# A change to a kernel

A Trainium2 kernel in Tile. Each change is traced through the code before it is run; then its result is given, and at the end why.

## The inputs

The reference program's inputs, by name, type and shape:

~~~text
L0_attn_a_x: float32 [2, 2048, 256]
L0_attn_a_gamma: float32 [256]
L0_attn_a_w_qkva: float32 [768, 256]
L0_attn_b_W_q: float32 [256, 1024]
L0_attn_b_W_k: float32 [256, 1024]
L0_attn_b_W_v: float32 [256, 1024]
L0_attn_b_W_o: float32 [1024, 256]
L0_ffn_W1: float32 [1024, 256]
L0_ffn_b1: float32 [1024]
L0_ffn_W2: float32 [256, 1024]
L0_ffn_b2: float32 [256]
~~~

## The kernel

This version passes the check below. Parts that the changes do not touch are left out, as marked.

~~~python
from contextlib import ExitStack
import concourse.bass as bass
import concourse.tile as tile
from concourse import mybir
from concourse.masks import make_identity, make_upper_triangular
from concourse._compat import with_exitstack
FP = mybir.dt.float32
AF = mybir.ActivationFunctionType
ALU = mybir.AluOpType
AX = mybir.AxisListType
P = 128
B, T, D = 2, 2048, 256
ND = D // P
FF = 4 * D
NF = FF // P
H, DK = 16, 64
NPR = H * DK // P
NCH = B * T // P
CPB = T // P
BC = 4
BT = BC * P
NBLK = T // BT
CH = 64
SQ = 32
NQ = P // SQ
HF, HB, HD, HK = NF // 2, BT // 2, D // 2, H * DK // 2
LN_EPS = 1e-5
RMS_EPS = 1e-12
# ... lines 29 to 44 left out
):
    nc = tc.nc
    xf = x.rearrange("b t d -> (b t) d")
    of = out.rearrange("b t d -> (b t) d")
    const = ctx.enter_context(tc.tile_pool(name="const", bufs=1))
    psum_pool = ctx.enter_context(tc.tile_pool(name="psum", bufs=1, space=bass.MemoryType.PSUM))
    rings = {"ps": list(range(8))}
    def bank(shape, name, tag="ps"):
        ring = rings[tag]
        ring.append(ring.pop(0))
        return psum_pool.tile(shape, FP, tag=f"bank{ring[-1]}", bufs=1, name=name)
    def three_rings():
        order = rings["ps"]
        rings.update(ps=order[:4], uT=order[4:6], oT=order[6:])
    x_sb = const.tile([P, NCH, D], FP, name="x_sb")
    b1_sb = const.tile([P, NF], FP, name="b1_sb")
    b2_sb = const.tile([P, D], FP, name="b2_sb")
    wq = const.tile([P, ND, H * DK], FP, tag="wq", name="wq")
    wk = const.tile([P, ND, H * DK], FP, tag="wk", name="wk")
    wv = const.tile([P, ND, H * DK], FP, tag="wv", name="wv")
    wo = const.tile([P, NPR, D], FP, name="wo")
    ident = const.tile([P, P], FP, name="ident")
    mask2 = const.tile([P, CH], FP, name="mask2")
    mhalf = const.tile([P, BC], FP, name="mhalf")
    wq_t = const.tile([P, 3, HK], FP, tag="wq_t", name="wq_t")
    wk_t = const.tile([P, 3, HK], FP, tag="wk_t", name="wk_t")
    wv_t = const.tile([P, 3, HK], FP, tag="wv_t", name="wv_t")
    norm_pool = ctx.enter_context(tc.tile_pool(name="norm", bufs=2))
    front_ctx = ctx.enter_context(ExitStack())
    early = front_ctx.enter_context(tc.tile_pool(name="early", bufs=1))
    wqkva = early.tile([P, ND, 3 * D], FP, name="wqkva")
    gam = early.tile([P, ND], FP, name="gam")
    w1 = early.tile([P, ND, FF], FP, name="w1")
    w2 = early.tile([P, NF, D], FP, name="w2")
    w1_s = early.tile([P, 3, HF * P], FP, name="w1_s")
    w2_t3 = early.tile([P, 3, HF, HD], FP, name="w2_t3")
    blocks = [b * CPB + k * BC for k in range(NBLK) for b in range(B)]
    def rows(ap, g0, n):
        return ap[g0 * P : (g0 + n) * P, :].rearrange("(c p) d -> p c d", p=P)
# ... lines 84 to 87 left out
    for part in (2, 1, 0):
# ... lines 89 to 95 left out
    for g0 in blocks[3:]:
# ... lines 97 to 100 left out
    mask = early.tile([P, P], FP, name="mask")
# ... lines 102 to 109 left out
    ones = early.tile([P, P], FP, name="ones")
# ... lines 111 to 114 left out
    def chunks(g0, n=BC):
        return list(range(g0, g0 + n))
    def norm_stats(pool, cs, rms=False, bias=False, between=None):
        n, g0 = len(cs), cs[0]
        st = pool.tile([P, BC, 6], FP, tag="st", name=f"st{g0}")
        mv = pool.tile([P, BC, 2], FP, tag="mv", name=f"mv{g0}")
        rs = pool.tile([P, BC], FP, tag="rs", name=f"rs{g0}")
        for c, g in enumerate(cs):
            nc.vector.bn_stats(st[:, c, :], x_sb[:, g, :])
            nc.vector.bn_aggr(mv[:, c, :], st[:, c, :])
            if between and c == n // 2 - 1:
                between()
        mean, var = mv[:, :n, 0], mv[:, :n, 1]
        r = rs[:, :n]
        if rms:
            nc.vector.tensor_scalar(r, var, LN_EPS, RMS_EPS * RMS_EPS / D, ALU.add, ALU.mult)
            nc.vector.tensor_tensor(r, r, var, ALU.max)
        else:
            nc.gpsimd.tensor_scalar_add(r, var, LN_EPS)
        nc.gpsimd.tensor_tensor(r, r, mhalf[:, :n], ALU.pow)
        nb = None
        if bias:
            nb = pool.tile([P, BC], FP, tag="nb", name=f"nb{g0}")
            nc.gpsimd.tensor_tensor(nb[:, :n], mean, r, ALU.mult)
            nc.gpsimd.tensor_scalar_mul(nb[:, :n], nb[:, :n], -1.0)
        return mv, rs, nb
    def norm_rows(pool, cs, stats, xn=None, **kw):
        mv, rs, nb = stats
        if xn is None:
            xn = pool.tile([P, len(cs), D], FP, tag="xn", name=f"xn{cs[0]}", **kw)
        for c, g in enumerate(cs):
            if nb is None:
                nc.vector.tensor_scalar(
                    xn[:, c, :], x_sb[:, g, :], mv[:, c, 0:1], rs[:, c : c + 1],
                    ALU.subtract, ALU.mult,
                )
            else:
# ... lines 152 to 154 left out
                )
        return xn
    def norm_turned(pool, cs, xn, rms=False, xnT=None, **kw):
        n, g0 = len(cs), cs[0]
        if xnT is None:
            xnT = pool.tile([P, ND, n * P], FP, tag="xnT", name=f"xnT{g0}", **kw)
        if not rms and ND * n * P <= 512:
            pt = bank([P, ND, n * P], f"pt{g0}")
            for d in range(ND):
                for c in range(n):
                    nc.tensor.transpose(
                        pt[:, d, c * P : (c + 1) * P], xn[:, c, d * P : (d + 1) * P], ident
                    )
            nc.scalar.copy(xnT, pt)
            return xnT
        xn = xn if isinstance(xn, list) else [xn]
        m = n // len(xn)
        for d in range(ND):
            pt = bank([P, n * P], f"pt{g0}_{d}")
            for c in range(n):
                nc.tensor.transpose(
                    pt[:, c * P : (c + 1) * P], xn[c // m][:, c % m, d * P : (d + 1) * P], ident
                )
            if rms:
                nc.scalar.activation(xnT[:, d, :], pt, AF.Copy, scale=gam[:, d : d + 1])
            else:
                nc.scalar.copy(xnT[:, d, :], pt)
        return xnT
    dram = ctx.enter_context(tc.tile_pool(name="dram", bufs=1, space=bass.MemoryType.DRAM))
    def squares_out(pool, nm, srcs, bufs):
        n = sum(src.shape[2] for src in srcs)
        sq = pool.tile([P, NQ, SQ, n], FP, tag="sq", bufs=bufs, name=f"sq{nm}")
        at = 0
        for src in srcs:
            to = sq[:, :, :, at : at + src.shape[2]].rearrange("p b j q -> p b q j")
            nc.vector.transpose(to, src)
            at += src.shape[2]
        dr = dram.tile([NQ, SQ, NQ, SQ * n], FP, tag=f"dsq{n}", bufs=6, name=f"dsq{nm}")
        nc.sync.dma_start(out=dr.rearrange("a i b c -> (a i) b c"), in_=sq.rearrange("p b j q -> p b (j q)"))
        return dr
    def squares_in(pool, nm, dr, bufs, tag="raw"):
        n = dr.shape[3] // SQ
        raw = pool.tile([P, P, n], FP, tag=tag, bufs=bufs, name=f"raw{nm}")
        for b in range(NQ):
            nc.sync.dma_start(
                out=raw[b * SQ : (b + 1) * SQ].rearrange("i (a j) q -> i a (j q)", a=NQ),
                in_=dr[:, :, b, :].rearrange("a i c -> i a c"),
            )
        return raw
    def norm_squares(pool, cs, xns, bufs, tag="raw", into=None):
        srcs = [xn.rearrange("t c (d b i) -> t b (c d) i", d=ND, b=NQ) for xn in xns]
        dr = squares_out(pool, f"xn{cs[0]}", srcs, bufs)
        return squares_in(pool, f"xn{cs[0]}", dr, into or bufs, tag)
    def norm_end(raw, xnT):
        nc.scalar.copy(
            xnT.rearrange("p d (c t) -> p d c t", t=P), raw.rearrange("p t (c d) -> p d c t", d=ND)
        )
        return xnT
    def ternary_sum(pool, w, name, on_vector):
        wf = w.rearrange("p c e -> p (c e)")
        n = wf.shape[1] // D
        part = pool.tile([P, n], FP, tag="part", name=f"part_{name}")
        if on_vector:
            nc.vector.tensor_reduce(
                part, wf.rearrange("p (a e) -> p a e", e=D), AX.X, ALU.add, apply_absolute_value=True
            )
            return part
        for k in range(n):
            size = pool.tile([P, D], FP, tag="abs", name=f"abs_{name}{k}")
            nc.scalar.activation(size, wf[:, k * D : (k + 1) * D], AF.Abs, accum_out=part[:, k : k + 1])
        return part
    def ternary_total(pool, part, name):
        tot = pool.tile([P, 1], FP, tag="tot", name=f"tot_{name}")
        nc.vector.tensor_reduce(tot, part, AX.X, ALU.add)
        return tot
    def ternary_scale(pool, w, tot, name):
        n = w.shape[1] * w.shape[2]
        pm = bank([P, 1], f"pm_{name}")
        nc.tensor.matmul(pm, lhsT=ones, rhs=tot, start=True, stop=True)
        hs = pool.tile([P, 1], FP, tag="hs", name=f"hs_{name}")
        nc.vector.tensor_scalar(hs, pm, 1.0 / (P * n), 1e-8, ALU.mult, ALU.max)
        nc.vector.tensor_scalar_mul(hs, hs, 0.5)
        nhs = pool.tile([P, 1], FP, tag="nhs", name=f"nhs_{name}")
        nc.vector.tensor_scalar_mul(nhs, hs, -1.0)
        return hs, nhs
    def ternary_part(pool, w, scale, part, name):
        hs, nhs = scale
        n = w.shape[1] * w.shape[2] // 4
        wf = w.rearrange("p c e -> p (c e)")[:, part * n : (part + 1) * n]
        t = pool.tile([P, n], FP, tag="t", name=f"t_{name}{part}")
        nc.vector.scalar_tensor_tensor(t, wf, hs, wf, ALU.is_gt, ALU.subtract)
        nc.vector.scalar_tensor_tensor(t, wf, nhs, t, ALU.is_lt, ALU.subtract)
        nc.gpsimd.tensor_tensor(wf, wf, t, ALU.subtract)
    def scan_part(pool, g0, n, xnT, e, last, between=None):
        nt = n * P
        ps = []
        for part in (2, 1, 0):
            pq = bank([P, BT], f"pq{g0}_{e}_{part}")
            col = part * D + e * P
            for d in range(ND):
                nc.tensor.matmul(
                    pq[:, :nt], lhsT=wqkva[:, d, col : col + P], rhs=xnT[:, d, :],
                    start=(d == 0), stop=(d == ND - 1),
                )
            ps.append(pq[:, :nt])
            if part == 2 and between:
                between()
        pa, pkv, pq = ps
        a = pool.tile([P, BT], FP, tag="a", name=f"a{g0}_{e}")
        nc.scalar.activation(a[:, :nt], pa, AF.Sigmoid)
        sc = pool.tile([P, BT], FP, tag="sc", name=f"sc{g0}_{e}")
        nc.vector.tensor_tensor_scan(sc[:, :nt], a[:, :nt], pkv, last.get(e, 0.0), ALU.mult, ALU.add)
        end = pool.tile([P, 1], FP, tag="end", bufs=6, name=f"end{g0}_{e}")
        nc.gpsimd.tensor_copy(end, sc[:, nt - 1 : nt])
        last[e] = end
        y = pool.tile([P, BT], FP, tag="y", name=f"y{g0}_{e}")
        nc.vector.tensor_tensor(y[:, :nt], sc[:, :nt], pq, ALU.mult)
        return y
    def scan_add(g0, n, ys):
        for e, y in enumerate(ys):
            py = bank([P, BC, P], f"py{g0}_{e}")
            for c in range(n):
                nc.tensor.transpose(py[:, c, :], y[:, c * P : (c + 1) * P], ident)
            xs = x_sb[:, g0 : g0 + n, e * P : (e + 1) * P]
            nc.vector.tensor_tensor(xs, xs, py[:, :n, :], ALU.add)
    def ffn_weights_in():
        lo, hi = slice(0, HF * P), slice(HF * P, FF)
        A11, A12, A21, A22 = w1[:, 0, lo], w1[:, 1, lo], w1[:, 0, hi], w1[:, 1, hi]
        S1, S2, S3, S4 = w1_s[:, 0, :], w1_s[:, 1, :], A21, w1_s[:, 2, :]
        nc.gpsimd.tensor_tensor(S1, A21, A22, ALU.add)
        nc.gpsimd.tensor_tensor(S2, S1, A11, ALU.subtract)
        nc.gpsimd.tensor_tensor(S3, A11, A21, ALU.subtract)
        nc.gpsimd.tensor_tensor(S4, A12, S2, ALU.subtract)
    def ffn_weights_out(first):
        lo, hi = slice(0, HF), slice(HF, NF)
        l, r = slice(0, HD), slice(HD, D)
        B11, B12, B21, B22 = w2[:, lo, l], w2[:, lo, r], w2[:, hi, l], w2[:, hi, r]
        T1, T2, T3, T4 = w2_t3[:, 0], w2_t3[:, 1], B12, w2_t3[:, 2]
        if first:
            nc.gpsimd.tensor_tensor(T1, B12, B11, ALU.subtract)
        else:
            nc.gpsimd.tensor_tensor(T2, B22, T1, ALU.subtract)
            nc.gpsimd.tensor_tensor(T3, B22, B12, ALU.subtract)
            nc.gpsimd.tensor_tensor(T4, B21, T2, ALU.subtract)
    kept = {}
    def ffn_weights_away():
        for nm, w in (("w1", w1), ("w1_s", w1_s), ("w2", w2), ("w2_t3", w2_t3)):
            kept[nm] = dram.tile(w.shape, FP, tag=f"d{nm}", name=f"d{nm}")
            nc.sync.dma_start(out=kept[nm], in_=w)
    def ffn_weights_back(w):
        for nm, t in w.items():
            flat = "p c e -> p (c e)" if len(t.shape) == 3 else "p c f e -> p (c f e)"
            t, k = t.rearrange(flat), kept[nm].rearrange(flat)
            for c in range(0, t.shape[1], 2 * D):
                nc.scalar.dma_start(out=t[:, c : c + 2 * D], in_=k[:, c : c + 2 * D])
                yield
    def weights_kv(w, t):
        l, r = slice(0, HK), slice(HK, H * DK)
        B11, B12, B21, B22 = w[:, 0, l], w[:, 0, r], w[:, 1, l], w[:, 1, r]
        T1, T2, T3, T4 = t[:, 0, :], t[:, 1, :], B12, t[:, 2, :]
        nc.gpsimd.tensor_tensor(T1, B12, B11, ALU.subtract)
        nc.gpsimd.tensor_tensor(T2, B22, T1, ALU.subtract)
        nc.gpsimd.tensor_tensor(T3, B22, B12, ALU.subtract)
        nc.gpsimd.tensor_tensor(T4, B21, T2, ALU.subtract)
    def ffn_rows(pool, g0, xnT, ts=None):
        if ts is None:
            t = pool.tile([P, 4, HB], FP, tag="xT", bufs=1, name=f"xT{g0}")
            ts = [t[:, i, :] for i in range(4)]
        l, r = slice(0, HB), slice(HB, BT)
        B11, B12, B21, B22 = xnT[:, 0, l], xnT[:, 0, r], xnT[:, 1, l], xnT[:, 1, r]
        T1, T2, T3, T4 = ts
        nc.gpsimd.tensor_tensor(T1, B12, B11, ALU.subtract)
        nc.gpsimd.tensor_tensor(T2, B22, T1, ALU.subtract)
        nc.gpsimd.tensor_tensor(T3, B22, B12, ALU.subtract)
        nc.gpsimd.tensor_tensor(T4, B21, T2, ALU.subtract)
        return xnT, ts
    def ffn_in(g0, rhs, hT, tags=("ps", "ps", "ps"), apart=False):
        xnT, (T1, T2, T3, T4) = rhs
        l, r = slice(0, HB), slice(HB, BT)
        lo, hi = slice(0, HF * P), slice(HF * P, FF)
        A11, A12, S3, A22 = w1[:, 0, lo], w1[:, 1, lo], w1[:, 0, hi], w1[:, 1, hi]
        S1, S2, S4 = w1_s[:, 0, :], w1_s[:, 1, :], w1_s[:, 2, :]
        B11, B21, B22 = xnT[:, 0, l], xnT[:, 1, l], xnT[:, 1, r]
        X, Y, Z = {}, {}, {}
        def product(at, a, name, tag, A, Bm):
            new = a not in at
            if new:
                at[a] = bank([P, 2, HB], f"h{name}{g0}_{a}", tag)
            for j in range(2):
                f = 2 * a + j
                nc.tensor.matmul(
                    at[a][:, j, :], lhsT=A[:, f * P : (f + 1) * P], rhs=Bm,
                    start=(new and j == 0), stop=True, skip_group_check=True,
                )
        def C(i, k, a):
            return hT[a + (2 if i == 2 else 0)][:, :, l if k == 1 else r]
        def gelu(i, k, a, src=None):
            for j in range(2):
                f = 2 * a + j + (HF if i == 2 else 0)
                out = C(i, k, a)[:, j, :]
                nc.scalar.activation(
                    out, out if src is None else src[:, j, :], AF.Gelu, bias=b1_sb[:, f : f + 1]
                )
        def p1(a):
            product(X, a, "x", tags[0], A11, B11)
            nc.scalar.copy(C(1, 1, a), X[a])
            if apart:
                nc.vector.tensor_tensor(C(1, 1, a), C(1, 1, a), Y[a], ALU.add)
        def p2(a):
            product(Y, a, "y", tags[1], A12, B21)
            if apart:
                return
            nc.vector.tensor_tensor(C(1, 1, a), C(1, 1, a), Y[a], ALU.add)
            if a == 1:
                gelu(1, 1, 0)
        def p6(a):
            product(X, a, "x", tags[0], S2, T2)
            nc.scalar.copy(C(1, 2, a), X[a])
            if apart:
                gelu(1, 1, a)
            elif a == 0:
                gelu(1, 1, 1)
        def p5(a):
            product(Z, a, "z", tags[2], S1, T1)
            nc.vector.tensor_copy(C(2, 2, a), Z[a])
        def p7(a):
            product(X, a, "x", tags[0], S3, T3)
            nc.vector.tensor_tensor(C(2, 2, a), C(2, 2, a), X[a], ALU.add)
            gelu(2, 2, a)
        def p3(a):
            product(Z, a, "z", tags[2], S4, B22)
            nc.vector.tensor_tensor(C(1, 2, a), C(1, 2, a), Z[a], ALU.add)
            if a == 1 or apart:
                gelu(1, 2, a)
        def p4(a):
            product(X, a, "x", tags[0], A22, T4)
            if a == 0 and not apart:
                gelu(1, 2, a)
            gelu(2, 1, a, X[a])
# ... lines 394 to 400 left out
        for p, a in order:
            p(a)
            yield
    def ffn_out(sums, g0, hT, store=False, tags=("ps", "ps", "ps")):
        l, r = slice(0, HB), slice(HB, BT)
        A11, A12 = [h[:, :, l] for h in hT[:2]], [h[:, :, l] for h in hT[2:]]
        A21, A22 = [h[:, :, r] for h in hT[:2]], [h[:, :, r] for h in hT[2:]]
        cl, cr = slice(0, HD), slice(HD, D)
        lo, hi = slice(0, HF), slice(HF, NF)
        B11, B21, B22, T3 = w2[:, lo, cl], w2[:, hi, cl], w2[:, hi, cr], w2[:, lo, cr]
        T1, T2, T4 = (w2_t3[:, i] for i in range(3))
        banks = {}
        def combine(out, a, b, op):
            for h in range(2):
                nc.vector.tensor_tensor(out[h], a[h], b[h], op)
        def product(name, tag, A, Bm, i, k):
            new = name not in banks
            if new:
                banks[name] = bank([P, 2, HD], f"o{name}{g0}", tag)
            for c in range(2):
                for f in range(HF):
                    nc.tensor.matmul(
                        banks[name][:, c, :], lhsT=A[f // 2][:, f % 2, c * P : (c + 1) * P], rhs=Bm[:, f, :],
                        start=(new and c == 0 and f == 0), stop=(f == HF - 1), skip_group_check=True,
                    )
            g = g0 + 2 * (i - 1)
            xs = x_sb[:, g : g + 2, cl if k == 1 else cr]
            nc.vector.tensor_tensor(xs, xs, banks[name], ALU.add)
        def room():
            t = next(sums)
            return [t[:, :2, :], t[:, 2:, :]]
        S1, S2 = room(), room()
        combine(S1, A21, A22, ALU.add)
        combine(S2, S1, A11, ALU.subtract)
        yield
        product("x", tags[0], A11, B11, 1, 1)
        S3, S4 = room(), room()
        combine(S3, A11, A21, ALU.subtract)
        combine(S4, A12, S2, ALU.subtract)
        yield
        product("z", tags[2], S1, T1, 2, 2)
        yield
        product("x", tags[0], S2, T2, 1, 2)
        yield
        product("y", tags[1], A12, B21, 1, 1)
        yield
        product("x", tags[0], S3, T3, 2, 2)
        yield
        product("z", tags[2], S4, B22, 1, 2)
        if store:
            nc.sync.dma_start(out=rows(of, g0, 2), in_=x_sb[:, g0 : g0 + 2, :])
        yield
        product("x", tags[0], A22, T4, 2, 1)
        if store:
            nc.sync.dma_start(out=rows(of, g0 + 2, 2), in_=x_sb[:, g0 + 2 : g0 + 4, :])
    def hidden_sums(pool, g0):
        t = pool.tile([P, 4, HF, HB], FP, tag="hS", bufs=1, name=f"hS{g0}")
        return (t[:, i] for i in range(4))
    def ffn_bias(g0):
        xs = x_sb[:, g0 : g0 + BC, :]
        nc.gpsimd.tensor_tensor(xs, xs, b2_sb.unsqueeze(1).to_broadcast([P, BC, D]), ALU.add)
    def hidden(pool, g0):
        t = pool.tile([P, NF, BT], FP, tag="hT", bufs=1, name=f"hT{g0}")
        return [t[:, 2 * i : 2 * i + 2, :] for i in range(NF // 2)]
    def run(steps, n=None):
        for _ in steps if n is None else zip(range(n), steps):
            pass
    def front(scan_pool, ffn_pool, tern_pool, then, later):
        last = [{} for _ in range(B)]
        units = [(blocks[0], 2), (blocks[0] + 2, 2)] + [(g0, BC) for g0 in blocks[1:]]
        st, xn, xnT, ys, fst, fn = {}, {}, {}, {}, {}, {}
        def s_(u, bias=True, between=None):
            g0, n = units[u]
            st[u] = norm_stats(scan_pool, chunks(g0, n), rms=True, bias=bias, between=between)
        def r_(u):
            xn[u] = norm_rows(scan_pool, chunks(*units[u]), st.pop(u))
        def t_(u):
            xnT[u] = norm_turned(scan_pool, chunks(*units[u]), xn.pop(u), rms=True)
        def q_(u, e, between=None):
            g0, n = units[u]
            ys.setdefault(u, []).append(scan_part(scan_pool, g0, n, xnT[u], e, last[g0 // CPB], between))
        def a_(u):
            scan_add(*units[u], ys.pop(u))
        def fs_(i):
            fst[i] = norm_stats(ffn_pool, chunks(blocks[i]), bias=True)
        def fr_(i):
            fn[i] = norm_rows(ffn_pool, chunks(blocks[i]), fst.pop(i), bufs=1)
        def ft_(i):
            fn[i] = norm_turned(ffn_pool, chunks(blocks[i]), fn[i], bufs=1)
        def fw_(i):
            fn[i] = ffn_rows(ffn_pool, blocks[i], fn[i])
        def tern(w, scale, part):
            ternary_part(tern_pool, w, scale, part, "w1" if w is w1 else "w2")
        scales = {}
        def quarters_1():
            scales[1] = ternary_scale(tern_pool, w1, tot1, "w1")
            tern(w1, scales[1], 0)
            tern(w1, scales[1], 1)
        def quarters_2():
            scales[2] = ternary_scale(tern_pool, w2, tot2, "w2")
            tern(w2, scales[2], 0)
        s_(0, bias=False)
        r_(0)
        s_(1, bias=False)
        r_(1)
        t_(0)
        q_(0, 0)
        s_(2)
        t_(1)
        q_(0, 1)
        tot1 = ternary_total(tern_pool, ternary_sum(tern_pool, w1, "w1", True), "w1")
        r_(2)
        q_(1, 0)
        s_(3)
        a_(0)
        t_(2)
        q_(1, 1)
        r_(3)
        q_(2, 0, quarters_1)
        sum2 = ternary_sum(tern_pool, w2, "w2", False)
        s_(4)
        a_(1)
        tern(w1, scales[1], 2)
        t_(3)
        q_(2, 1)
        r_(4)
        tern(w1, scales[1], 3)
        ffn_weights_in()
        tot2 = ternary_total(tern_pool, sum2, "w2")
        q_(3, 0)
        fs_(0)
        a_(2)
        t_(4)
        q_(3, 1, quarters_2)
        fr_(0)
        tern(w2, scales[2], 1)
        q_(4, 0)
        fs_(1)
        a_(3)
        tern(w2, scales[2], 2)
        ft_(0)
        q_(4, 1)
        fw_(0)
        tern(w2, scales[2], 3)
        for i in range(len(blocks)):
            u = i + 4
            g0 = blocks[i]
            hT = hidden(ffn_pool, g0)
            if i > 2 and i - 3 < len(later):
                later[i - 3]()
            if i == 2:
                ffn_weights_away()
            steps = ffn_in(g0, fn.pop(i), hT)
            run(steps, 4)
            if i == 0:
                ffn_weights_out(True)
                ffn_weights_out(False)
            elif i + 1 == len(blocks):
                then[0]()
            def middle():
                run(steps, 3)
                if u < len(units):
                    a_(u)
            def outputs():
                run(steps, 2)
                if i + 1 < len(blocks):
                    fr_(i + 1)
                else:
                    then[1]()
                if i > 0 and u + 1 < len(units):
                    r_(u + 1)
                run(steps, 2)
            def rest():
                nonlocal steps
                middle()
                run(steps)
                steps = ffn_out(hidden_sums(ffn_pool, g0), g0, hT)
                outputs()
            if i == 0:
                s_(5, between=rest)
            else:
                rest()
            run(steps, 1)
            if i + 1 < len(blocks):
                ft_(i + 1)
                fw_(i + 1)
                ffn_bias(blocks[i + 1])
                if i == 0:
                    r_(5)
                elif i == 1:
                    ffn_bias(blocks[0])
            else:
                then[2]()
            run(steps, 2)
            if u + 1 < len(units):
                t_(u + 1)
            run(steps)
            if u + 1 < len(units):
                q_(u + 1, 0)
            if i + 2 < len(blocks):
                fs_(i + 2)
            if u + 2 < len(units):
                s_(u + 2)
            if u + 1 < len(units):
                q_(u + 1, 1)
    def attention(keep, pool, state, last):
        halves = [slice(0, CH), slice(CH, P)]
        def feats(h, p):
            return slice(p * P + h * DK, p * P + (h + 1) * DK)
        steps = [(b, n) for n in range(CPB) for b in range(B)]
        d = [dict() for _ in steps]
        before = {}
        act, dve = nc.scalar.copy, nc.vector.tensor_copy
        def pair_sums(n):
            x = pairs[n]
            S = pool.tile([P, 4, P], FP, tag="S", bufs=1, name=f"S{n}")
            l, r = slice(0, P), slice(P, 2 * P)
            x11, x12, x21, x22 = x[:, 0, l], x[:, 1, l], x[:, 0, r], x[:, 1, r]
            for o, a, b_, op in (
                (S[:, 0, :], x21, x22, ALU.add), (S[:, 1, :], S[:, 0, :], x11, ALU.subtract),
                (S[:, 2, :], x11, x21, ALU.subtract), (S[:, 3, :], x12, S[:, 1, :], ALU.subtract),
            ):
                nc.gpsimd.tensor_tensor(o, a, b_, op)
            pairs[n] = x, S
        class Seven:
            def __init__(self, n, nm, tag):
                x, S = pairs[n]
                self.n, self.nm, self.tag = n, nm, tag
                l, r = slice(0, P), slice(P, 2 * P)
                lo, hi = slice(0, HK), slice(HK, 2 * HK)
                w, c = {"qT": (wq, wq_t), "kN": (wk, wk_t), "vN": (wv, wv_t)}[nm]
                self.A = {
                    1: x[:, 0, l], 2: x[:, 1, l], 4: x[:, 1, r],
                    3: S[:, 3, :], 5: S[:, 0, :], 6: S[:, 1, :], 7: S[:, 2, :],
                }
                self.B = {
                    1: w[:, 0, lo], 7: w[:, 0, hi], 2: w[:, 1, lo], 3: w[:, 1, hi],
                    4: c[:, 2, :], 5: c[:, 0, :], 6: c[:, 1, :],
                }
            def take(self):
                shape = [P, NPR, P] if self.nm == "qT" else [P, H * DK]
                bufs = 3 if self.nm == "kN" else 4
                o = [keep.tile(shape, FP, tag=self.nm, bufs=bufs, name=f"{self.nm}{b}_{self.n}") for b in range(B)]
                for b in range(B):
                    d[B * self.n + b][self.nm] = o[b]
                if self.nm == "qT":
                    lo, hi = slice(0, NPR // 2), slice(NPR // 2, NPR)
                    self.C = {11: o[0][:, lo, :], 12: o[0][:, hi, :], 21: o[1][:, lo, :], 22: o[1][:, hi, :]}
                else:
                    lo, hi = slice(0, HK), slice(HK, 2 * HK)
                    self.C = {11: o[0][:, lo], 12: o[0][:, hi], 21: o[1][:, lo], 22: o[1][:, hi]}
            def product(self, at, i, tag=None):
                new = tag is not None
                shape = [P, NPR // 2, P] if self.nm == "qT" else [P, HK]
                if new:
                    setattr(self, at, bank(shape, f"h{self.nm}{self.n}_{at}", tag))
                to = getattr(self, at)
                if self.nm == "qT":
                    for j in range(NPR // 2):
                        nc.tensor.matmul(
                            to[:, j, :], lhsT=self.B[i][:, j * P : (j + 1) * P], rhs=self.A[i],
                            start=(new and j == 0), stop=True, skip_group_check=True,
                        )
                else:
                    nc.tensor.matmul(
                        to, lhsT=self.A[i], rhs=self.B[i], start=new, stop=True, skip_group_check=True
                    )
            def add(self, c, at):
                nc.vector.tensor_tensor(self.C[c], self.C[c], getattr(self, at), ALU.add)
            def go(self, *which):
                for i in which:
                    if i == 2:
                        self.product("Y", 2, "ps")
                    elif i == 1:
                        self.take()
                        self.product("X", 1, self.tag)
                        act(self.C[11], self.X)
                    elif i == 0:
                        self.add(11, "Y")
                    elif i == 5:
                        self.product("Z", 5, self.tag)
                        act(self.C[22], self.Z)
                    elif i == 6:
                        self.product("X", 6)
                        act(self.C[12], self.X)
                    elif i == 7:
                        self.product("X", 7)
                        self.add(22, "X")
                    elif i == 3:
                        self.product("Z", 3)
                        self.add(12, "Z")
                    elif i == 4:
                        self.product("X", 4)
                        act(self.C[21], self.X)
        def turned(src, s, nm, tag):
            b, n = steps[s]
            t = pool.tile([P, NPR, P], FP, tag=tag, bufs=2, name=f"{nm}{b}_{n}")
            for g in range(2):
                pt = bank([P, 4, P], f"h{nm}{b}_{n}_{g}")
                for j in range(4):
                    nc.tensor.transpose(pt[:, j, :], src(4 * g + j), ident)
                nc.vector.tensor_copy(t[:, 4 * g : 4 * g + 4, :], pt)
            d[s][nm] = t
        mask8 = mask2.unsqueeze(1).to_broadcast([P, NPR, CH])
        def products(s, left, nm):
            b, n = steps[s]
            banks = [bank([P, NPR, CH], f"h{nm}{b}_{n}_{h}") for h in range(2)]
            for p in range(NPR):
                for c in range(2):
                    for h in range(2):
                        nc.tensor.matmul(
                            banks[h][halves[c], p, :], lhsT=d[s][left][halves[h], p, halves[c]],
                            rhs=d[s]["qT"][halves[h], p, halves[c]], start=True, stop=True,
                        )
            d[s][nm] = pool.tile([P, 2, NPR, CH], FP, tag=nm, bufs=1, name=f"{nm}{b}_{n}")
            for h in range(2):
                nc.vector.tensor_tensor(d[s][nm][:, h], banks[h], mask8, ALU.mult)
        def inter(s, sums, nm):
            b, n = steps[s]
            banks = [bank([P, NPR, CH], f"h{nm}{b}_{n}_{c}", nm) for c in range(2)]
            for p in range(NPR):
                for c in range(2):
                    if d[s][sums][c] is None:
                        continue
                    for h in range(2):
                        nc.tensor.matmul(
                            banks[c][halves[h ^ c], p, :], lhsT=d[s][sums][c][halves[h], p, :],
                            rhs=d[s]["qT"][halves[h], p, halves[c]],
                            start=(p == 0), stop=False, skip_group_check=True,
                        )
            d[s][nm + "b"] = banks
        def intra(s, sums, nat, pm, nm):
            b, n = steps[s]
            banks = d[s][nm + "b"]
            for p in range(NPR):
                for c in range(2):
                    for h in range(2):
                        nc.tensor.matmul(
                            banks[c][halves[h ^ c], p, :], lhsT=d[s][nat][halves[c], feats(h, p)],
                            rhs=d[s][pm][halves[c], h, p, :],
                            start=(d[s][sums][c] is None and p == 0), stop=True,
                            skip_group_check=True,
                        )
        def evict(s, nm, copy=act):
            b, n = steps[s]
            banks = d[s][nm + "b"]
            t = pool.tile([P, NPR, P], FP, tag=nm, bufs=2 if nm == "uT" else 1, name=f"{nm}{b}_{n}")
            copy(t[:, :, halves[0]], banks[0])
            for h in range(2):
                copy(t[halves[h], :, halves[1]], banks[1][halves[h ^ 1], :, :])
            d[s][nm] = t
        def update(s, left, right, sums):
# ... lines 753 to 764 left out
            for c in range(len(banks)):
                t = state.tile([P, NPR, DK], FP, tag=f"{sums}{b}", bufs=3, name=f"{sums}{b}_{n}_{c}")
# ... lines 767 to 787 left out
        def turn_squares(s, nm, src):
            d[s]["d" + nm] = squares_out(pool, nm + "{}_{}".format(*steps[s]), [src], 2)
        def turn_rows(s, nm):
            d[s]["r" + nm] = squares_in(pool, nm + "{}_{}".format(*steps[s]), d[s]["d" + nm], 2)
        def turn_end(s, nm):
            b, n = steps[s]
            t = pool.tile([P, NPR, P], FP, tag=nm, bufs=1, name=f"{nm}{b}_{n}")
            act(t, d[s]["r" + nm].rearrange("p t q -> p q t"))
            d[s][nm] = t
        def keys_out(s):
            turn_squares(s, "kT", d[s]["kN"].rearrange("t (q b i) -> t b q i", q=NPR, b=NQ))
        def units_out(s):
            turn_squares(s, "uN", d[s]["uT"].rearrange("f q (b i) -> f b q i", b=NQ))
        def units_end(s):
            turn_end(s, "uN")
            d[s]["uN"] = d[s]["uN"].rearrange("p a e -> p (a e)")
        def units(s):
            uT = d[s]["uT"]
            turned(lambda p: uT[:, p, :], s, "uN", "raw")
            d[s]["uN"] = d[s]["uN"].rearrange("p a e -> p (a e)")
        NS = len(steps)
# ... lines 809 to 833 left out
        for s in range(NS):
# ... lines 835 to 955 left out
            if not first and n + 2 < CPB:
                xnT = norm_pool.tile([P, ND, B * P], FP, tag="xnT", bufs=1, name=f"xnT{n + 2}")
# ... lines 958 to 986 left out
    def pair(n):
        return [b * CPB + n for b in range(B)]
    def attention_stats():
        pairs[0] = norm_stats(norm_pool, pair(0), bias=True)
    def attention_rows():
        pairs[0] = norm_rows(norm_pool, pair(0), pairs[0])
    def attention_turned():
        pairs[0] = norm_turned(norm_pool, pair(0), pairs[0], bufs=1)
    class Last:
        g0 = blocks[0]
        def __init__(self, keep, pool):
            self.keep, self.pool = keep, pool
        def room(self, tag, shape, name):
            return self.keep.tile(shape, FP, tag=tag, bufs=3 if tag == "kN" else 4, name=f"{name}{self.g0}")
        def stats(self, g0=None):
            g0 = self.g0 if g0 is None else g0
            self.st = [norm_stats(norm_pool, chunks(g0 + c, 2), bias=True) for c in (0, 2)]
        def rows(self, g0=None):
            g0 = self.g0 if g0 is None else g0
            self.xn = [norm_rows(norm_pool, chunks(g0 + c, 2), st) for c, st in zip((0, 2), self.st)]
        def second_stats(self):
            self.stats(blocks[1])
        def second_rows(self):
            self.rows(blocks[1])
        def second_squares(self):
            self.raw = norm_squares(self.pool, chunks(blocks[1]), self.xn, 2)
        def second_turned(self):
            self.xnT = norm_end(self.raw, self.room("vN", [P, ND, BT], "xnT1_"))
        def turned(self):
            xnT = self.room("qT", [P, ND, BT], "xnT")
            norm_turned(None, chunks(self.g0), self.xn, xnT=xnT)
            ts = const.tile([P, 4, HB], FP, tag="wq_t", name="xT_last")
            self.rhs = ffn_rows(None, self.g0, xnT, [ts[:, i, :] for i in range(4)])
            ffn_bias(self.g0)
        def weights(self, one):
            nonlocal w1, w1_s, w2, w2_t3
            pairs = (("w1", "wk"), ("w1_s", "wk_t")) if one else (("w2", "wv"), ("w2_t3", "wv_t"))
            w = {nm: const.tile(kept[nm].shape, FP, tag=tag, name=f"{nm}_back") for nm, tag in pairs}
            if one:
                w1, w1_s = w.values()
            else:
                w2, w2_t3 = w.values()
            self.parts = ffn_weights_back(w)
        def part(self, n=1):
            if hasattr(self, "parts"):
                run(self.parts, n)
        def begin(self, first):
            if first:
                self.hT = [None] * 4
                self.steps = ffn_in(self.g0, self.rhs, self.hT, ("uT", "ps", "uT"), apart=True)
            for i in range(2):
                at = 2 * i + (0 if first else 1)
                self.hT[at] = self.room("kN" if first else "vN", [P, 2, BT], f"hT{at}_")
        def fill(self, n):
            run(self.steps, n)
        def out(self):
            if not hasattr(self, "outs"):
                sums = (self.room(tag, [P, HF, HB], f"hS{i}_") for i, tag in enumerate(("qT", "qT", "kN", "vN")))
                self.outs = ffn_out(sums, self.g0, self.hT, True, ("uT", "ps", "oT"))
            run(self.outs, 1)
# ... lines 1047 to 1049 left out
    with (
        tc.tile_pool(name="scan", bufs=2) as scan_pool,
        tc.tile_pool(name="ffn1", bufs=2) as ffn_pool,
        tc.tile_pool(name="tern", bufs=2) as tern_pool,
        tc.manual_schedule(engines=by_hand),
    ):
        warm = bank([P, P], "warm")
        for _ in range(12):
            nc.tensor.matmul(warm, lhsT=ones, rhs=ones, start=True, stop=True)
        table = scan_pool.tile([P, 1], FP, tag="table", name="table")
# ... lines 1060 to 1066 left out
    with tc.tile_pool(name="keep", bufs=3) as keep_pool:
        with (
            tc.tile_pool(name="attn", bufs=1) as attn_pool,
            tc.tile_pool(name="state", bufs=1) as state_pool,
# ... lines 1071 to 1074 left out
        with tc.tile_pool(name="ffn2", bufs=1) as ffn_pool, tc.manual_schedule(engines=by_hand):
# ... lines 1076 to 1078 left out
            for i, g0 in enumerate(blocks):
# ... lines 1080 to 1093 left out
                if more:
                    if i > 0:
                        xnT = norm_end(raw, ffn_pool.tile([P, ND, BT], FP, tag="xnT", name=f"xnT{g1}"))
# ... lines 1097 to 1101 left out
def kernel(**inputs):
# ... lines 1103 to 1107 left out
    def given(name):
        return _np.asarray(inputs[name])
# ... lines 1110 to 1124 left out
    for name, a in laid_out.items():
        a = _np.ascontiguousarray(a)
        arrays[f"in_{name}_dram"] = a
        args.append(nc.dram_tensor(f"in_{name}_dram", a.shape, _mybir.dt.from_np(a.dtype), kind="ExternalInput").ap())
    out = nc.dram_tensor("out_0_dram", (B, T, D), _mybir.dt.float32, kind="ExternalOutput").ap()
# ... lines 1130 to 1134 left out
~~~

## The check

Each version is built for the chip and then run in the instruction-level simulator with its race detector on. The run must end, and the outputs must be finite and agree with the reference within bounds. A version can fail by a data race, a semaphore race, a deadlock, NaN or inf, wrong values, a read of memory that it has not written, or a refusal by the build. The simulator fills memory that was never written with NaN and refuses most reads of bytes that still belong to an earlier tile. Tile gives a tile its slot at its first write; tiles of one tag take their slots in the order in which the code first writes them, while other ready work may be reordered; a deadlock over slots is found when the kernel is built.

## Change 1, to the kernel above

~~~diff
--- before.py
+++ after.py
@@ -260,16 +260,79 @@
             if part == 2 and between:
                 between()
         pa, pkv, pq = ps
+        a, kq = scan_room(pool, g0, e)
+        nc.scalar.activation(a[:, :nt], pa, AF.Sigmoid)
+        return scan_rows(pool, g0, e, nt, a, kq, pkv, pq, last)
+    def scan_room(pool, g0, e):
         a = pool.tile([P, BT], FP, tag="a", name=f"a{g0}_{e}")
-        nc.scalar.activation(a[:, :nt], pa, AF.Sigmoid)
-        sc = pool.tile([P, BT], FP, tag="sc", name=f"sc{g0}_{e}")
-        nc.vector.tensor_tensor_scan(sc[:, :nt], a[:, :nt], pkv, last.get(e, 0.0), ALU.mult, ALU.add)
+        return a, pool.tile([P, 2, BT], FP, tag="kq", name=f"kq{g0}_{e}")
+    def scan_rows(pool, g0, e, nt, a, kq, kv, q, last):
+        sc, y = kq[:, 0, :nt], kq[:, 1, :nt]
+        nc.vector.tensor_tensor_scan(sc, a[:, :nt], kv, last.get(e, 0.0), ALU.mult, ALU.add)
         end = pool.tile([P, 1], FP, tag="end", bufs=6, name=f"end{g0}_{e}")
         nc.gpsimd.tensor_copy(end, sc[:, nt - 1 : nt])
         last[e] = end
-        y = pool.tile([P, BT], FP, tag="y", name=f"y{g0}_{e}")
-        nc.vector.tensor_tensor(y[:, :nt], sc[:, :nt], pq, ALU.mult)
+        nc.vector.tensor_tensor(y, sc, q, ALU.mult)
         return y
+    def scan_weights(room):
+        w = wqkva.rearrange("p d (a e f) -> p d a e f", a=3, e=ND)
+        A11, A12, A21, A22 = w[:, 0, :, 0], w[:, 1, :, 0], w[:, 0, :, 1], w[:, 1, :, 1]
+        S1, S2, S4 = (room[:, i, : 3 * P].rearrange("p (a f) -> p a f", a=3) for i in range(3))
+        nc.gpsimd.tensor_tensor(S1, A21, A22, ALU.add)
+        nc.gpsimd.tensor_tensor(S2, S1, A11, ALU.subtract)
+        nc.gpsimd.tensor_tensor(A21, A11, A21, ALU.subtract)
+        nc.gpsimd.tensor_tensor(S4, A12, S2, ALU.subtract)
+        return {1: A11, 2: A12, 3: S4, 4: A22, 5: S1, 6: S2, 7: A21}
+    def scan_seven(pool, g0, A, rhs, to):
+        xnT, (T1, T2, T3, T4) = rhs
+        l, r = slice(0, HB), slice(HB, BT)
+        Bm = {1: xnT[:, 0, l], 2: xnT[:, 1, l], 3: xnT[:, 1, r], 4: T4, 5: T1, 6: T2, 7: T3}
+        to.extend(scan_room(pool, g0, e) for e in range(ND))
+        a = [t[0].unsqueeze(1) for t in to]
+        kq = [t[1] for t in to]
+        C = {
+            (t, 10 * (e + 1) + h + 1): o[e][:, :, (l, r)[h]]
+            for t, o in (("a", a), ("kq", kq)) for e in range(ND) for h in range(2)
+        }
+        banks = {}
+        def product(t, at, i):
+            new = (t, at) not in banks
+            parts = (2,) if t == "a" else (1, 0)
+            if new:
+                banks[t, at] = bank([P, len(parts), HB], f"q{t}{at}{g0}")
+            for j, part in enumerate(parts):
+                nc.tensor.matmul(
+                    banks[t, at][:, j, :], lhsT=A[i][:, part, :], rhs=Bm[i],
+                    start=(new and j == 0), stop=True, skip_group_check=True,
+                )
+        def add(t, c, at):
+            nc.vector.tensor_tensor(C[t, c], C[t, c], banks[t, at], ALU.add)
+        for t in ("a", "kq"):
+            product(t, "x", 1)
+            nc.scalar.copy(C[t, 11], banks[t, "x"])
+            product(t, "y", 2)
+            add(t, 11, "y")
+        for t in ("a", "kq"):
+            product(t, "x", 6)
+            nc.scalar.copy(C[t, 12], banks[t, "x"])
+            product(t, "z", 5)
+            nc.scalar.copy(C[t, 22], banks[t, "z"])
+        yield
+        product("a", "x", 7)
+        add("a", 22, "x")
+        nc.scalar.activation(C["a", 22], C["a", 22], AF.Sigmoid)
+        product("a", "z", 3)
+        add("a", 12, "z")
+        nc.scalar.activation(a[0], a[0], AF.Sigmoid)
+        product("kq", "x", 7)
+        add("kq", 22, "x")
+        product("a", "x", 4)
+        nc.scalar.activation(C["a", 21], banks["a", "x"], AF.Sigmoid)
+        yield
+        product("kq", "z", 3)
+        add("kq", 12, "z")
+        product("kq", "x", 4)
+        nc.scalar.copy(C["kq", 21], banks["kq", "x"])
     def scan_add(g0, n, ys):
         for e, y in enumerate(ys):
             py = bank([P, BC, P], f"py{g0}_{e}")
@@ -481,6 +544,12 @@
             ys.setdefault(u, []).append(scan_part(scan_pool, g0, n, xnT[u], e, last[g0 // CPB], between))
         def a_(u):
             scan_add(*units[u], ys.pop(u))
+        held = []
+        def y_(u):
+            e = len(ys.setdefault(u, []))
+            a, kq = held[e]
+            g0, n = units[u]
+            ys[u].append(scan_rows(scan_pool, g0, e, n * P, a, kq, kq[:, 0, :], kq[:, 1, :], last[g0 // CPB]))
         def fs_(i):
             fst[i] = norm_stats(ffn_pool, chunks(blocks[i]), bias=True)
         def fr_(i):
@@ -555,12 +624,15 @@
             if i == 0:
                 ffn_weights_out(True)
                 ffn_weights_out(False)
+                scan_A = scan_weights(wv_t)
             elif i + 1 == len(blocks):
                 then[0]()
             def middle():
                 run(steps, 3)
-                if u < len(units):
+                if i == 0:
                     a_(u)
+                elif i > 1 and u - 1 < len(units):
+                    a_(u - 1)
             def outputs():
                 run(steps, 2)
                 if i + 1 < len(blocks):
@@ -584,25 +656,39 @@
             if i + 1 < len(blocks):
                 ft_(i + 1)
                 fw_(i + 1)
-                ffn_bias(blocks[i + 1])
                 if i == 0:
                     r_(5)
-                elif i == 1:
-                    ffn_bias(blocks[0])
             else:
                 then[2]()
-            run(steps, 2)
+            scans = i > 0 and u < len(units)
+            if scans:
+                y_(u)
+            run(steps, 1)
+            if scans:
+                y_(u)
+            run(steps, 1)
+            seven = None
             if u + 1 < len(units):
                 t_(u + 1)
+                held.clear()
+                ts = wq_t.rearrange("p a e -> p (a e)")[:, : 4 * HB].rearrange("p (a e) -> p a e", a=4)
+                rhs = ffn_rows(None, None, xnT[u + 1], [ts[:, j, :] for j in range(4)])
+                seven = scan_seven(scan_pool, units[u + 1][0], scan_A, rhs, held)
             run(steps)
-            if u + 1 < len(units):
-                q_(u + 1, 0)
+            if i + 1 < len(blocks):
+                ffn_bias(blocks[i + 1])
+                if i == 1:
+                    ffn_bias(blocks[0])
+            if seven:
+                run(seven, 1)
             if i + 2 < len(blocks):
                 fs_(i + 2)
+            if seven:
+                run(seven, 1)
             if u + 2 < len(units):
-                s_(u + 2)
-            if u + 1 < len(units):
-                q_(u + 1, 1)
+                s_(u + 2, between=lambda: run(seven))
+            if seven:
+                run(seven)
     def attention(keep, pool, state, last):
         halves = [slice(0, CH), slice(CH, P)]
         def feats(h, p):
~~~

### Trace

1. The hunks in order.
   - Hunk 1: `scan_part` now takes `a` and a joint tile `kq` [P, 2, BT] from `scan_room`. Tags `sc` and `y` disappear. `scan_rows` scans into `kq[:, 0]` and multiplies into `kq[:, 1]`. New `scan_weights` writes `wv_t` and the A21 quarter of `wqkva`. New `scan_seven` takes six PSUM banks and writes `a` and `kq`.
   - Hunk 2: `held` and `y_`.
   - Hunk 3: `scan_A = scan_weights(wv_t)` at i = 0. `middle` calls `a_(4)` at i = 0 and `a_(u - 1)` from i = 2.
   - Hunk 4: `ffn_bias` moves later, `y_(u)` runs twice, T1 to T4 go into `wq_t`, and the generator `seven` replaces the two `q_` calls.

2. Are the seven products the right algebra? The column of `wqkva` is `part * D + e * P + f`, so `(a e f)` with a = 3 and e = 2 matches it. X holds P1, then P1+P6, then +P7, then +P4. Z holds P5, then +P3. Hence C11 = P1+P2, C12 = P1+P6+P5+P3, C22 = P5+P1+P6+P7 and C21 = P1+P6+P7+P4. With `T4 = B21 - T2` and `S4 = A12 - S2` these are the correct quarters.

3. Do the flags hold in a shared bank? The `kq` banks are [P, 2, 256] fp32, exactly 2 KiB. `start=(new and j == 0)` clears the bank once. The j = 1 product finds clear bits and overwrites, as the Trainium skill's PSUM page says for groups on disjoint columns. Later products add. This closes.

4. Parts and order in `kq`: `parts = ... (1, 0)` puts part 1 (kv) in `kq[:, 0]` and part 0 (q) in `kq[:, 1]`. `y_` passes them in that order. The in-place scan and multiply use exactly equal addresses for input and output. `scan_weights` overwrites A21 after `q_(4, 1)`, the last reader of the raw quarter, in code order. Closed by the fact that no `q_` call follows.

5. Scratch lifetimes: `wv_t` and `wq_t` are also attention weights' scratch. `later[0]` runs at i = 3, before the last `seven`, and its body is left out. Whether it touches these tiles cannot be settled, so the verdict does not rest on it.

6. Generator stepping: `zip(range(n), steps)` asks the range first, so no step is lost. At i = 1, `y_(5)` reads `held` before `held.clear()`, and `held` is refilled by the first `run(seven, 1)`. At i = 3, u + 2 = 9, so `s_` is skipped and the final `run(seven)` finishes unit 8. The bookkeeping closes.

7. Are block inputs ready? `a_(5)` runs at i = 2 and `fs_(4)` at the end of i = 2. `a_(8)` runs at i = 5 and `fs_(7)` at the end of i = 5. `ffn_bias(blocks[i + 1])` still follows `fr_(i + 1)`. These close.

8. Slots of `kq` in the prologue. The pool is `scan_pool` with `bufs=2`, and `scan_room` gives no `bufs`, so there are two slots, one unit's worth. `q_(1, 0)` stands before `a_(0)`, so scan (1, 0) on the Vector engine waits for the transposes of y (0, 0). On TensorE only the `q_(1, 0)` matmuls precede those transposes. Counting banks from `warm` = 1, `a_(0)` takes allocations 15 and 16, that is banks 7 and 8, formerly `pt` of unit 1, which ScalarE evicts. Nothing there needs the blocked scan. `a_(1)` takes allocations 26 and 27, on banks 2 and 3 last held by a `pt` and a `pa`, both read by ScalarE. The prologue runs.

9. Slots of `kq` in the loop, first trip. At i = 0, `a_(4)` in `middle` frees both slots, and `seven` for unit 5 takes them at the end of i = 0. No wait is unsatisfied.

10. Second trip, i = 1 (u = 5). `middle` calls no `a_`, since the test is `i == 0` or `i > 1`. `y_(5)` twice writes y into `kq[:, 1]` of both unit 5 tiles. At the end, `seven` for unit 6 calls `scan_room` for e = 0 and 1, asking for two more `kq` tiles. The first write is `nc.scalar.copy(C[t, 11], banks[t, "x"])` with t = "kq", into e = 0. Who releases that slot? The last reader of unit 5's tile (5, 0) is the transpose in `scan_add`, called from `a_(u - 1)` at i = 2, where u - 1 = 5. In the old order `a_(5)` ran at i = 1, before `q_(6, 0)`; the diff moved it an iteration later and left two slots.

11. Can TensorE reach those transposes first? In code order, the unit 6 loop next issues `product("kq", "x", 6)` into the bank that the blocked copy must still read. That matmul waits for the copy, the copy waits for slot (5, 0), and the slot waits for transposes that stand after this matmul, after the rest of `seven` and after seven steps of the i = 2 `ffn_in`. TensorE completes matmuls in program order, so in code order this is a cycle.

12. Could other scheduling hoist the transposes? `py` takes its bank from the same eight-tag ring with `bufs=1`, and tiles of a tag are first written in code order. Number `seven`'s banks n to n+5: ax, ay, kqx, kqy, az, kqz. The part of `ffn_in` that fixes the order of its products is left out. If five or six of its banks are taken by `middle`, the two `py` tiles fall on n+3, n+4 or on n+4, n+5. The first pair includes kqy, freed only by `add("kq", 11, "y")`, which needs the blocked (6, 0) tile. The second includes kqz, freed only after reads that wait on the `kq` tiles. Either way hoisting meets the same cycle through the banks.

13. Operand legality, briefly: GpSimd touches only SBUF in `scan_weights` and `ffn_rows`; PSUM is read by ScalarE and VectorE, one PSUM operand each. `wq_t` supplies 1024 of 1536 columns. No fault here.

14. Weighing: the arithmetic, bank flags and stepping hold, and the hidden `later` body stays open. The slot cycle at i = 1 is met on the printed order and appears before any output could be compared. Four `kq` tiles would have to live at once in two slots. The forecast is that scheduling stops on a deadlock over `kq`, most likely while the kernel is built.

Verdict before the run: it deadlocks (chance of passing: 4 in 100).

### Result

The version deadlocked.

~~~text
DeadlockException: Deadlock detected!
Tile kq24_0_1127 (needed by I-1139, InstTensorCopy from kernel.py::312) is waiting for a slot of tag 'kq' of pool 'scan' (bufs=2); all of that tag's slots are held by kq8_0_854, kq8_1_856.
If the tiles on a line above must be live at the same time, raise bufs= for their tag or give some of them another tag.
  line 1216, in kernel: with _tile.TileContext(nc) as tc:
~~~

## Trying a fix

Step 10 found this fault. `blocks[4]` is 8 and `blocks[5]` is 24, so `kq8_0` and `kq8_1` are unit 5's tiles holding both slots, and `kq24_0` is unit 6's. The repair must place `a_(5)` between the second `y_(5)` and `seven`'s first step.

~~~diff
--- before.py
+++ after.py
@@ -632,6 +632,4 @@
                 if i == 0:
                     a_(u)
-                elif i > 1 and u - 1 < len(units):
-                    a_(u - 1)
             def outputs():
                 run(steps, 2)
@@ -680,4 +678,6 @@
                 if i == 1:
                     ffn_bias(blocks[0])
+            if scans:
+                a_(u)
             if seven:
                 run(seven, 1)
~~~

Each unit's `y` tiles are now read before the next `seven` writes `kq`, for units 5 to 8, with no added SBUF. The two `py` banks follow the end of `ffn_out`, so their earlier holders are read by instructions already issued. `fs_` still sees finished rows. The main risk is unprinted: `later[0]` at i = 3 may use `wq_t` or `wv_t` before the last `seven`, which would give wrong values. Chance of passing: 77 in 100.

The patched version passed the check.

The run confirms that calling `a_(u)` after both `y_(u)` removes the deadlock; it was not run on a chip. This cures the fault, giving up the delay of `a_` to the next `middle`. "The repair must place" is too strong: a `y` tile outside `kq` could keep that delay. Unit 8 has no next `seven`, so the forecast's "units 5 to 8" fits only 5 to 7. The stated risk guessed at left-out lines.

## Why change 1 failed

The deciding rule, that the live tiles of one tag may not exceed its `bufs`, is in the message; how late the readers come is in the code. Before the change, `y` had a tag of its own, and `a_(u)` in `middle` read both tiles before `q_(u + 1, 0)` asked for another. That order protected the two slots.

On a chip. The build stops while the instructions are being ordered, so no program exists and nothing reaches a chip.

The trace in hindsight. Step 10 decided the case, and both the message and the passing run bear it out. The patched version also passes through the prologue with two slots, as step 8 found, and its values agree with the reference, which supports steps 2 to 4. Step 12 rested on the left-out product order in `ffn_in`; neither the message nor the run shows which of its two bank pairs applies. Step 5 rightly left `later[0]` open: the patched version keeps `wq_t` and `wv_t` as the change has them and passes, so no wrong value came of it in this check.

To carry over. When a change delays a tile's last reader past the next unit's first write under the same tag, count the tiles live together against `bufs`, then check whether the releasing instruction itself depends on the waiting write, through an engine's order, a data dependency or another slot.
